# A change to a kernel

A Trainium2 kernel in raw Bass. Each change is traced through the code before it is run; then its result is given, and at the end why.

## The inputs

From the reference program:

~~~python
kernel_name = 'mk_adj_preln_d2_adj_512_bb5bd6'
~~~

The reference program's inputs, by name, type and shape:

~~~text
x: float32 [64, 256, 512]
adj: float32 [64, 256, 256]
L0_gnn_Wq_w: float32 [512, 512]
L0_gnn_Wq_b: float32 [512]
L0_gnn_Wk_w: float32 [512, 512]
L0_gnn_Wk_b: float32 [512]
L0_gnn_Wv_w: float32 [512, 512]
L0_gnn_Wv_b: float32 [512]
L1_gnn_W: float32 [512, 512]
L1_gnn_b: float32 [512]
~~~

## The kernel

This version passes the check below. Parts that the changes do not touch are left out, as marked.

~~~python
import concourse.bass as bass
from concourse import mybir
from contextlib import ExitStack
B, N, D = 64, 256, 512
P = 128
NT = N // P
DC = D // P
HD = D // 2
EPS = 1e-5
def gnn_program(nc, x, adj, wq, bq, wk, bk, wv, bv, w, b, out):
    fp32, f32r = mybir.dt.float32, mybir.dt.float32r
    ALU, ACT, AX = mybir.AluOpType, mybir.ActivationFunctionType, mybir.AxisListType
    ctx = ExitStack()
    with ctx:
        def sb(name, shape, dt=fp32):
            return ctx.enter_context(nc.sbuf_tensor(name, shape, dt))
        def sem(name):
            return ctx.enter_context(nc.semaphore(name))
        def sems(name, n=2):
            return [sem(f"{name}{k}") for k in range(n)]
        m_hi, m_lo = sb("m_hi", [P, DC, D], f32r), sb("m_lo", [P, DC, D], f32r)
        with nc.sbuf_tensor("wt", [P, 7, 2, HD + 2], fp32) as wt:
            pass
        wt_lo, wt_hi = sb("wt_lo", [P, 7, 2, HD + 2], f32r), sb("wt_hi", [P, 7, 2, HD + 2], f32r)
        c_cols = sb("c_cols", [P, 4, 2, 2])
        w_hi, w_lo = sb("w_hi", [P, DC, D], f32r), sb("w_lo", [P, DC, D], f32r)
# ... lines 27 to 35 left out
        adj_in = sb("adj_in", [P, NT, N])
        adj_blocks = sb("adj_blocks", [P, NT, N])
        dn_row = sb("dn_row", [P, N])
# ... lines 39 to 41 left out
        h_dram = nc.dram_tensor("h_scratch", (N, D), fp32, kind="Internal").ap()
        h_blocks, ht = sb("h_blocks", [P, DC, N]), sb("ht", [P, DC, N])
        ht_hi, ht_lo = sb("ht_hi", [P, DC, N], f32r), sb("ht_lo", [P, DC, N], f32r)
# ... lines 45 to 47 left out
        g_hi, g_lo = sb("g_hi", [P, DC, N], f32r), sb("g_lo", [P, DC, N], f32r)
        adjt = sb("adjt", [P, NT, N])
        e = sb("e", [P, NT, N])
        p = sb("p", [P, NT, N])
        p_hi, p_lo = sb("p_hi", [P, NT, N], f32r), sb("p_lo", [P, NT, N], f32r)
        with nc.sbuf_tensor("v", [P, NT, 2, HD + 2], fp32) as v:
            pass
        v_lo, v_hi = sb("v_lo", [P, NT, 2, HD + 2], f32r), sb("v_hi", [P, NT, 2, HD + 2], f32r)
# ... lines 56 to 59 left out
        hat_hi, hat_lo = sb("hat_hi", [P, NT, N], f32r), sb("hat_lo", [P, NT, N], f32r)
        h1_hi, h1_lo = sb("h1_hi", [P, NT, D], f32r), sb("h1_lo", [P, NT, D], f32r)
        z_hi, z_lo = sb("z_hi", [P, DC, N], f32r), sb("z_lo", [P, DC, N], f32r)
# ... lines 63 to 67 left out
        adj_kept, unused_a = sb("adj_kept", [P, NT, N]), sb("unused_a", [P, NT, N])
# ... lines 69 to 79 left out
        ps = ctx.enter_context(nc.psum_tensor("ps", [P, 8, 512], fp32))
        G, Z, O1 = 0, 2, 4
        HT = (2, 4)
        O, O_LAST = (6, 2), (6, 0)
        VA, VB, VC, VD = 4, 5, 6, 7
# ... lines 85 to 88 left out
        B11, T3, B21, B22, T1, T2, T4 = range(7)
        S1, S2, S3, S4 = range(4)
        V1, V2, V3, V4, V5, V6, V7 = range(7)
# ... lines 92 to 99 left out
        w_hi_ready, w_lo_ready = sem("w_hi_ready"), sem("w_lo_ready")
# ... lines 101 to 115 left out
        ht_done, ht_hi_ready, ht_lo_ready = sems("ht_done"), sems("ht_hi_ready"), sems("ht_lo_ready")
        vk_ready = sems("vk_ready")
        g_done, g_hi_ready, g_lo_ready = sems("g_done"), sems("g_hi_ready"), sems("g_lo_ready")
        v_done, v_hi_ready, v_lo_ready = sems("v_done", 7), sems("v_hi_ready", 3), sems("v_lo_ready", 3)
        v_p1_ready, v_p5_ready, v_u2_ready, v_u3_ready = (
            sem("v_p1_ready"), sem("v_p5_ready"), sem("v_u2_ready"), sem("v_u3_ready"))
        v12_ready, v21_ready, v22_ready = sem("v12_ready"), sem("v21_ready"), sem("v22_ready")
        ht_sum_ready, ht_sum_hi_ready, ht_sum_lo_ready = (
            sem("ht_sum_ready"), sem("ht_sum_hi_ready"), sem("ht_sum_lo_ready"))
        s_done, e_ready, p_ready = sems("s_done"), sems("e_ready"), sems("p_ready")
        p_hi_ready, p_lo_ready = sems("p_hi_ready"), sems("p_lo_ready")
        rinv_ready, o_done = sems("rinv_ready"), sems("o_done")
        xb_ready, x1_ready = sem("xb_ready"), sems("x1_ready")
        hat_hi_ready, hat_ready, hat_lo_ready = sem("hat_hi_ready"), sem("hat_ready"), sem("hat_lo_ready")
        h1_ready, h1_lo_ready = sems("h1_ready"), sems("h1_lo_ready")
        z_done, z_hi_ready, z_lo_ready = sems("z_done"), sems("z_hi_ready"), sems("z_lo_ready")
        s_sum_ready, sd_ready, x1b_ready = sem("s_sum_ready"), sem("sd_ready"), sems("x1b_ready")
        o1_done, y_ready = sems("o1_done"), sems("y_ready")
        block = ctx.enter_context(nc.Block())
        def load_blocks(sp, graph):
            rows = graph.rearrange("(i r t q j) -> q r t i j", i=N // 32, r=32, t=NT, q=P // 32, j=32)
            for q in range(P // 32):
                sp.dma_start(adj_blocks[q * 32:(q + 1) * 32].rearrange("r t (i j) -> r t i j", j=32),
                             rows[q]).then_inc(blocks_loaded, 16)
        def load_h_blocks(sp):
            rows = h_dram.rearrange("(g r) (c q j) -> q r c g j", r=32, c=DC, q=P // 32, j=32)
            for q in range(P // 32):
                sp.dma_start(h_blocks[q * 32:(q + 1) * 32].rearrange("r c (g j) -> r c g j", j=32),
                             rows[q]).then_inc(h_blocks_loaded, 16)
        def halves(row):
            return row.rearrange("p (a n) -> p a n", a=2)
        def steps(eng, step):
            step(0, prev=False, main=False, ahead=True)
            step(1, prev=False, main=True, ahead=True)
            step(2, prev=True, main=True, ahead=True, older=False)
            step(3, prev=True, main=True, ahead=True, third=True)
            with eng.Fori(4, B - 1) as this:
                step(this, prev=True, main=True, ahead=True)
            step(B - 1, prev=True, main=True, ahead=True, second=False)
            step(B, prev=True, main=True, ahead=False, second=False)
            step(B + 1, prev=True, main=False, ahead=False, second=False)
        @block.sync
        def _(sp):
# ... lines 159 to 164 left out
            load_blocks(sp, adj.rearrange("g n m -> (g n m)")[0:N * N])
            sp.dma_start(w_in[:], w.rearrange("(c p) d -> p c d", p=P)).then_inc(w_loaded, 16)
            adj_flat, x_flat = adj.rearrange("g n m -> (g n m)"), x.rearrange("g n d -> (g n d)")
            def load_x(this):
                x_second = x_flat[bass.ds(sp.snap((this + 1) * (N * D)), N * D)]
                sp.dma_start(x_in[:], x_second.rearrange("(t p d) -> p t d", p=P, d=D)).then_inc(x_loaded, 16)
            def load_adj(this):
                adj_next = adj_flat[bass.ds(sp.snap(this * (N * N)), N * N)]
                sp.wait_ge(rsum_ready, this)
                sp.dma_start(adj_in[:], adj_next.rearrange("(t p n) -> p t n", p=P, n=N)).then_inc(adj_loaded, 16)
            def load_xb(this):
                x_this = x_flat[bass.ds(sp.snap((this - 1) * (N * D)), N * D)]
# ... lines 177 to 179 left out
            def step(this, prev, main, ahead, older=True, second=True, third=False):
                if prev and not older:
                    load_xb(this)
                if prev and ahead:
# ... lines 184 to 190 left out
                if prev and older:
                    for t in range(NT):
                        sp.wait_ge(y_ready[t], this - 2)
                        sp.dma_start(out[this - 3, t * P:(t + 1) * P, :], y[:, t, :]).then_inc(stored, 16)
                if main and ahead and not third:
                    load_adj(this)
                if prev and ahead:
# ... lines 198 to 218 left out
                if main and ahead:
                    sp.wait_ge(adjt_ready, this)
                    load_blocks(sp, adj_flat[bass.ds(sp.snap(this * (N * N)), N * N)])
# ... lines 222 to 226 left out
            sp.wait_ge(y_ready[0], B)
            sp.dma_start(out[B - 1, 0:P, :], y[:, 0, :]).then_inc(stored, 16)
            for a in range(2):
                sp.wait_ge(y_ready[1], B + a)
                sp.dma_start(out[B - 1, P:2 * P, a * HD:(a + 1) * HD], y[:, 1, a * HD:(a + 1) * HD]).then_inc(stored, 16)
            sp.wait_ge(stored, B * 16 * NT + 16)
        @block.gpsimd
        def _(pool):
# ... lines 235 to 258 left out
            def ht_sums(this):
# ... lines 260 to 263 left out
                pool.tensor_tensor(ht_sum[:, S3], a11, a21, ALU.subtract).then_inc(ht_sum_ready, 1)
                pool.wait_ge(ht_sum_ready, 4 * this - 3)
                pool.tensor_tensor(ht_sum[:, S2], ht_sum[:, S1], a11, ALU.subtract).then_inc(ht_sum_ready, 1)
                pool.wait_ge(ht_sum_ready, 4 * this - 1)
                pool.tensor_tensor(ht_sum[:, S4], a12, ht_sum[:, S2], ALU.subtract).then_inc(ht_sum_ready, 1)
            def ht_sums_low_half(this, k):
                pair = slice(2 * k, 2 * k + 2)
                pool.wait_ge(ht_sum_ready, 4 * this)
                pool.wait_ge(ht_sum_hi_ready, 2 * this - 1 + k)
                pool.tensor_tensor(ht_sum_lo[:, pair], ht_sum[:, pair], ht_sum_hi[:, pair].bitcast(fp32),
                                   ALU.subtract).then_inc(ht_sum_lo_ready, 1)
# ... lines 275 to 277 left out
            def diagonal_ones(graph, behind_ht_low):
                pool.wait_ge(adjt_ready, graph)
                pool.wait_ge(p_ready[1], graph)
                if behind_ht_low:
                    pool.wait_ge(ht_lo_ready[1], graph + 1)
# ... lines 283 to 286 left out
            def hat_low(graph, older):
                pool.wait_ge(hat_hi_ready, graph)
                if older:
                    pool.wait_ge(z_done[1], graph - 1)
                pool.tensor_tensor(hat_lo[:], adjt[:], hat_hi[:].bitcast(fp32), ALU.subtract).then_inc(hat_lo_ready, 1)
            def step(this, prev, main, ahead, older=True, second=True, third=False):
# ... lines 293 to 313 left out
                if main and prev:
# ... lines 315 to 321 left out
                    else:
                        pool.wait_ge(h1_lo_ready[1], this - 1)
                    x_with_bias(this)
                if ahead and not main:
# ... lines 326 to 331 left out
                if main and not prev:
                    x_power(this + 1)
                    pool.wait_ge(w_loaded, 16)
                    pool.tensor_copy(w_hi[:], w_in[:]).then_inc(w_hi_ready, 1)
# ... lines 336 to 339 left out
                if main and ahead:
                    pool.wait_ge(v_done[V3], this)
                    if prev and not older:
                        pool.wait_ge(ht_lo_ready[1], this + 1)
# ... lines 344 to 347 left out
        @block.scalar
        def _(act):
# ... lines 350 to 358 left out
            def m_high():
                for c in range(DC):
                    act.wait_ge(m_done, c + 1)
                    act.activation(m_hi[:, c, :], ps[:, W_BANKS[c], :], ACT.Copy).then_inc(m_hi_ready, 1)
# ... lines 363 to 367 left out
            def wt_high():
                act.wait_ge(c_cols_ready, 1)
                act.activation(wt_hi[:, B11:B21 + 1:2, :, HD:HD + 2], c_cols[:, 0:2], ACT.Copy)
                act.activation(wt_hi[:, T2:T4 + 1, :, HD:HD + 2], c_cols[:, 2:4], ACT.Copy).then_inc(wt_hi_ready, 1)
                for block in (B11, T2, T1, T4, B21, T3, B22):
                    if block == B11:
                        act.wait_ge(wvt_kept[0], 2)
                    elif block in (B21, B22):
                        act.wait_ge(wvt_kept[1], 2)
                    else:
                        act.wait_ge(t_ready, {T1: 1, T2: 2, T3: 3, T4: 4}[block])
                    act.activation(wt_hi[:, block, :, 0:HD], wt[:, block, :, 0:HD], ACT.Copy).then_inc(wt_hi_ready, 1)
            def keep_p1(this):
                act.wait_ge(v_done[V1], this)
                act.activation(v_p1[:], ps[:, VA, 0:HD + 2], ACT.Copy).then_inc(v_p1_ready, 1)
            def keep_p5(this):
                act.wait_ge(v_done[V5], this)
                act.activation(v_p5[:], ps[:, VC, 0:HD], ACT.Copy).then_inc(v_p5_ready, 1)
            def ht_sums_high(this):
                for k in range(2):
                    pair = slice(2 * k, 2 * k + 2)
                    act.wait_ge(ht_sum_ready, 4 * this - 1 + k)
                    act.activation(ht_sum_hi[:, pair], ht_sum[:, pair], ACT.Copy).then_inc(ht_sum_hi_ready, 1)
            def g_high(j, this):
                act.wait_ge(g_done[j], this)
                for m in range(2 * j, 2 * j + 2):
                    last = act.activation(g_hi[:, m, :], ps[:, G + j, m % 2 * N:m % 2 * N + N],
# ... lines 395 to 422 left out
            def z_high(graph):
                for j in range(2):
                    act.wait_ge(z_done[j], graph)
                    act.activation(z_hi[:, 2 * j:2 * j + 2, :].rearrange("p c n -> p (c n)"),
                                   ps[:, Z + j, :], ACT.Copy).then_inc(z_hi_ready[j], 1)
            def hat_high(this):
                act.wait_ge(hat_ready, this)
                act.activation(hat_hi[:], adjt[:], ACT.Copy).then_inc(hat_hi_ready, 1)
            def step(this, prev, main, ahead, older=True, second=True, third=False):
                if main and prev and not older:
                    ht_sums_high(this)
                if main and ahead and prev:
# ... lines 435 to 447 left out
                if prev:
                    if main and not older:
                        keep_p1(this)
                    for t in range(NT):
# ... lines 452 to 454 left out
                        act.activation(h1_hi[:, t, :], x1[:, t, :], ACT.Relu, scale=sc_1[:, t:t + 1],
                                       bias=nb_1[:, t:t + 1]).then_inc(h1_ready[t], 1)
# ... lines 457 to 463 left out
                if main:
# ... lines 465 to 473 left out
                    act.wait_ge(v_done[V2], this)
                    act.activation(v_hi[:, 0, 0, 0:HD], ps[:, VA, 0:HD], ACT.Copy).then_inc(v_hi_ready[0], 1)
# ... lines 476 to 484 left out
                    act.activation(v_hi[:, 0, 1, 0:HD], v[:, 0, 1, 0:HD], ACT.Copy).then_inc(v_hi_ready[1], 1)
                if ahead and not main:
# ... lines 487 to 490 left out
                    for j in range(2):
                        act.wait_ge(ht_ready[j], this + 1)
                        act.activation(ht_hi[:, 2 * j:2 * j + 2, :].rearrange("p c n -> p (c n)"),
                                       ht[:, 2 * j:2 * j + 2, :].rearrange("p c n -> p (c n)"),
                                       ACT.Copy).then_inc(ht_hi_ready[j], 1)
# ... lines 496 to 500 left out
                if prev and older and (ahead or not main):
                    z_high(this - 1)
                if main:
                    act.wait_ge(v21_ready, this)
                    act.wait_ge(v22_ready, this)
                    act.activation(v_hi[:, 1, :, 0:HD], v[:, 1, :, 0:HD], ACT.Copy).then_inc(v_hi_ready[2], 1)
                    if second and prev and older:
                        x_squares(this + 2)
                    for t in range(NT):
                        act.wait_ge(s_done[t], this)
                        act.wait_ge(vk_ready[t], this)
                        act.activation(e[:, t, :], ps[:, G + t, 0:N], ACT.Exp,
                                       bias=vk[:, t:t + 1]).then_inc(e_ready[t], 1)
                    for t in range(NT):
                        act.wait_ge(p_ready[t], this)
                        act.activation(p_hi[:, t, :], p[:, t, :], ACT.Copy).then_inc(p_hi_ready[t], 1)
                if main and not ahead:
                    z_high(this - 1)
                if main and ahead:
                    for j in range(2):
                        act.wait_ge(*((ht_ready[j], this + 1) if prev else (ht_done[j], this + 1)))
                        act.activation(ht_hi[:, 2 * j:2 * j + 2, :].rearrange("p c n -> p (c n)"),
                                       ht[:, 2 * j:2 * j + 2, :].rearrange("p c n -> p (c n)") if prev
                                       else ps[:, HT[1] + j, :],
                                       ACT.Copy).then_inc(ht_hi_ready[j], 1)
                if main and not prev:
                    hat_high(this)
                    act.wait_ge(ht_sum_ready, 4 * this)
                    for j in range(2):
                        act.wait_ge(ht_lo_ready[j], this + 1)
# ... lines 531 to 536 left out
        @block.vector
        def _(dve):
            dve.memset(ones[:], 1.0).then_inc(consts_ready, 1)
            dve.wait_ge(consts_ready, 1)
            dve.tensor_copy(v_hi[:, :, 0, HD:HD + 2], ones[:, 0:2 * NT].rearrange("p (t a) -> p t a", t=NT))
            dve.tensor_scalar(v_lo[:, :, 0, HD:HD + 2], ones[:, 0:2 * NT].rearrange("p (t a) -> p t a", t=NT),
# ... lines 543 to 559 left out
            def m_low():
                for c in range(DC):
                    dve.wait_ge(m_hi_ready, c + 1)
                    dve.tensor_tensor(m_lo[:, c, :], ps[:, W_BANKS[c], :], m_hi[:, c, :].bitcast(fp32),
# ... lines 564 to 575 left out
            def wt_sums():
                def half(block):
                    return wt[:, block, :, 0:HD]
                dve.wait_ge(wvt_kept[0], 2)
                dve.tensor_tensor(half(T1), half(T3), half(B11), ALU.subtract).then_inc(t_ready, 1)
# ... lines 581 to 583 left out
                dve.tensor_tensor(half(T2), half(B22), half(T1), ALU.subtract).then_inc(t_ready, 1)
                dve.tensor_tensor(half(T3), half(B22), half(T3), ALU.subtract).then_inc(t_ready, 1)
                dve.wait_ge(t_ready, 2)
                dve.tensor_tensor(half(T4), half(B21), half(T2), ALU.subtract).then_inc(t_ready, 1)
            def wt_low():
                dve.wait_ge(wt_hi_ready, 1)
                dve.tensor_tensor(wt_lo[:, B11:B21 + 1:2, :, HD:HD + 2], c_cols[:, 0:2],
                                  wt_hi[:, B11:B21 + 1:2, :, HD:HD + 2].bitcast(fp32), ALU.subtract)
                dve.tensor_tensor(wt_lo[:, T2:T4 + 1, :, HD:HD + 2], c_cols[:, 2:4],
                                  wt_hi[:, T2:T4 + 1, :, HD:HD + 2].bitcast(fp32), ALU.subtract).then_inc(wt_lo_ready, 1)
                dve.wait_ge(t_ready, 4)
                for k, block in enumerate((B11, T2, T1, T4, B21, T3, B22)):
                    dve.wait_ge(wt_hi_ready, k + 2)
                    dve.tensor_tensor(wt_lo[:, block, :, 0:HD], wt[:, block, :, 0:HD],
                                      wt_hi[:, block, :, 0:HD].bitcast(fp32), ALU.subtract).then_inc(wt_lo_ready, 1)
            def w_low(part):
                dve.wait_ge(w_hi_ready, 1)
                dve.tensor_tensor(w_lo[:, part], w_in[:, part], w_hi[:, part].bitcast(fp32),
                                  ALU.subtract).then_inc(w_lo_ready, 1)
            def g_low(j, this):
                dve.wait_ge(g_hi_ready[j], this)
                for m in range(2 * j, 2 * j + 2):
                    last = dve.scalar_tensor_tensor(
                        g_lo[:, m, :], ps[:, G + j, m % 2 * N:m % 2 * N + N], u_col[:, m:m + 1],
                        g_hi[:, m, :].bitcast(fp32), ALU.add, ALU.subtract)
                last.then_inc(g_lo_ready[j], 1)
            def value_u2(this):
                dve.wait_ge(v_done[V6], this)
                dve.wait_ge(v_p1_ready, this)
                dve.tensor_tensor(v_u2[:], ps[:, VB, 0:HD + 2], v_p1[:], ALU.add).then_inc(v_u2_ready, 1)
            def value_u3(this):
                dve.wait_ge(v_done[V7], this)
                dve.tensor_tensor(v_u3[:], ps[:, VB, 0:HD + 2], v_p1[:], ALU.add).then_inc(v_u3_ready, 1)
            def value_sums(this):
                dve.wait_ge(v_done[V4], this)
                dve.wait_ge(v_u3_ready, this)
                dve.tensor_tensor(v[:, 1, 0, 0:HD], ps[:, VD, 0:HD], v_u3[:, 0:HD], ALU.add).then_inc(v21_ready, 1)
                dve.scalar_tensor_tensor(vk[:, 1:2], ps[:, VD, HD:HD + 1], bb_col[:, 0:1], v_u3[:, HD:HD + 1],
                                         ALU.add, ALU.add).then_inc(vk_ready[1], 1)
                dve.wait_ge(v_done[V3], this)
# ... lines 624 to 627 left out
            def value_low(this):
                dve.wait_ge(v_hi_ready[0], this)
                dve.tensor_tensor(v_lo[:, 0, 0, 0:HD], ps[:, VA, 0:HD], v_hi[:, 0, 0, 0:HD].bitcast(fp32),
                                  ALU.subtract).then_inc(v_lo_ready[0], 1)
                dve.tensor_scalar(vk[:, 0:1], ps[:, VA, HD:HD + 1], bb_col[:, 0:1], None,
                                  ALU.add).then_inc(vk_ready[0], 1)
            def value_low_upper(this):
                dve.wait_ge(v_hi_ready[1], this)
                dve.tensor_tensor(v_lo[:, 0, 1, 0:HD], v[:, 0, 1, 0:HD], v_hi[:, 0, 1, 0:HD].bitcast(fp32),
                                  ALU.subtract).then_inc(v_lo_ready[1], 1)
            def value_low_lower(this):
                dve.wait_ge(v_hi_ready[2], this)
                dve.tensor_tensor(v_lo[:, 1, :, 0:HD], v[:, 1, :, 0:HD], v_hi[:, 1, :, 0:HD].bitcast(fp32),
                                  ALU.subtract).then_inc(v_lo_ready[2], 1)
# ... lines 642 to 651 left out
            def transpose_h(this):
                dve.wait_ge(h_blocks_loaded, (this - 1) * (16 * P // 32))
                dve.wait_ge(ht_sum_ready, 4 * this)
                for j in range(2):
                    dve.wait_ge(ht_hi_ready[j], this)
                    dve.wait_ge(ht_lo_ready[j], this)
                    dve.transpose(ht[:, 2 * j:2 * j + 2, :].rearrange("p c n -> p (c n)"),
                                  h_blocks[:, 2 * j:2 * j + 2, :].rearrange("p c n -> p (c n)")).then_inc(ht_ready[j], 1)
            def transpose_adjacency(this, prev):
                dve.wait_ge(blocks_loaded, this * (16 * P // 32))
                if prev:
                    dve.wait_ge(hat_lo_ready, this - 1)
# ... lines 664 to 671 left out
            def z_low(graph):
                for j in range(2):
                    dve.wait_ge(z_hi_ready[j], graph)
                    dve.tensor_tensor(z_lo[:, 2 * j:2 * j + 2, :].rearrange("p c n -> p (c n)"),
                                      ps[:, Z + j, :],
                                      z_hi[:, 2 * j:2 * j + 2, :].rearrange("p c n -> p (c n)").bitcast(fp32),
# ... lines 678 to 681 left out
            def h1_low(t, graph):
                dve.wait_ge(h1_ready[t], graph)
                dve.tensor_tensor(h1_lo[:, t, :], h1[:, t, :], h1_hi[:, t, :].bitcast(fp32),
                                  ALU.subtract).then_inc(h1_lo_ready[t], 1)
            def ht_low(graph, bank):
                for j in range(2):
                    dve.wait_ge(ht_hi_ready[j], graph)
                    dve.tensor_tensor(ht_lo[:, 2 * j:2 * j + 2, :].rearrange("p c n -> p (c n)"),
                                      ht[:, 2 * j:2 * j + 2, :].rearrange("p c n -> p (c n)") if bank is None
                                      else ps[:, bank + j, :],
                                      ht_hi[:, 2 * j:2 * j + 2, :].rearrange("p c n -> p (c n)").bitcast(fp32),
                                      ALU.subtract).then_inc(ht_lo_ready[j], 1)
            def result(t, graph, scale):
                dve.wait_ge(o1_done[t], graph)
                dve.wait_ge(x1b_ready[t], graph)
                dve.scalar_tensor_tensor(y[:, t, :], ps[:, O1 + t, :], scale[:, t:t + 1], x1b[:, t, :],
                                         ALU.mult, ALU.add).then_inc(y_ready[t], 1)
# ... lines 699 to 709 left out
            def keep_x1(t, graph, banks=O):
                bank = banks[t]
                dve.wait_ge(o_done[t], graph)
                dve.reciprocal(rinv[:, t:t + 1], ps[:, bank, HD:HD + 1]).then_inc(rinv_ready[t], 1)
                dve.wait_ge(rinv_ready[t], graph)
                dve.scalar_tensor_tensor(halves(x1[:, t, :]), ps[:, bank:bank + 2, 0:HD], rinv[:, t:t + 1],
# ... lines 716 to 731 left out
            def p_low(this):
                for t in range(NT):
                    dve.wait_ge(p_hi_ready[t], this)
                    dve.tensor_tensor(p_lo[:, t, :], p[:, t, :], p_hi[:, t, :].bitcast(fp32),
                                      ALU.subtract).then_inc(p_lo_ready[t], 1)
            def step(this, prev, main, ahead, older=True, second=True, third=False):
                if prev and not main:
                    dve.wait_ge(xb_ready, this - 1)
                    dve.wait_ge(dn_ready, this - 1)
                    keep_x1(0, this - 1, O_LAST)
                    last_variance(0, this - 1)
                    keep_x1(1, this - 1, O_LAST)
# ... lines 744 to 751 left out
                    dve.wait_ge(y_ready[0], this - 2)
                    dve.wait_ge(y_ready[1], this - 2)
                if prev and main:
# ... lines 755 to 762 left out
                    if older:
                        dve.wait_ge(y_ready[1], this - 2)
# ... lines 765 to 785 left out
                    if not older:
                        value_u2(this)
                        w_low(slice(0, 2))
# ... lines 789 to 808 left out
                if prev and not older:
# ... lines 810 to 812 left out
                    w_low(slice(2, DC))
                if prev and ahead and older:
# ... lines 815 to 817 left out
                if ahead and not main:
                    x_mean(this + 1)
                    x_variance(this + 1)
                    x_shift(this + 1)
                    for c in range(2):
                        dve.wait_ge(wvt_done, c + 1)
                        dve.tensor_copy(wt[:, B11:B11 + 2, c, 0:HD], halves(ps[:, WV_BANKS[c], :])).then_inc(wvt_kept[0], 1)
                    for j in range(2):
                        dve.wait_ge(ht_done[j], this + 1)
                        dve.tensor_copy(ht[:, 2 * j:2 * j + 2, :].rearrange("p c n -> p (c n)"),
                                        ps[:, HT[0] + j, :]).then_inc(ht_ready[j], 1)
                    transpose_adjacency(this + 1, False)
                    turn_dn(this + 1, False)
                if main:
                    if not prev:
                        x_shift(this + 1)
                    value_u3(this)
                    value_sums(this)
                    if not prev or older:
                        value_low(this)
                    if second and prev and older:
                        x_mean(this + 2)
                if prev and older and (ahead or not main):
                    z_low(this - 1)
                if prev and not main:
                    sums_of_l(this - 1, True)
                    dve.wait_ge(sd_ready, this - 1)
                    add_bias(0, this - 1)
                    add_bias(1, this - 1)
                if main:
                    value_low_upper(this)
                    value_low_lower(this)
                    if second and prev:
                        x_variance(this + 2)
                    dve.wait_ge(adjt_ready, this)
                    for t in range(NT):
                        dve.wait_ge(e_ready[t], this)
                        dve.tensor_tensor(p[:, t, :], e[:, t, :], adjt[:, t, :], ALU.mult).then_inc(p_ready[t], 1)
                    if second and prev and older:
                        x_shift(this + 2)
                    p_low(this)
                    if prev and not older:
                        transpose_h(this)
                        ht_low(this + 1, None)
                if main and not ahead:
                    z_low(this - 1)
                if main and not prev:
                    ht_low(this + 1, HT[1])
                if main and ahead and (not prev or older):
                    sums_of_l(this, prev)
                if main and ahead and prev and older:
                    ht_low(this + 1, None)
                if main and prev and not older:
                    x_shift(this + 2)
                    dve.wait_ge(xb_ready, this)
                    for t in range(NT):
                        keep_x1(t, this)
                        last = x1_stats(t, this)
                    last.then_inc(bn_1_done, 1)
                if ahead and not main:
                    ht_low(this + 1, HT[0])
                    m_low()
                    wt_sums()
                    x_mean(this + 2)
                    wt_low()
                if main and not prev:
                    x_mean(this + 2)
                if prev and main and ahead:
                    if older:
                        dve.wait_ge(stored, (this - 2) * (16 * NT))
                    result(0, this - 1, d)
                    result(1, this - 1, d)
                if prev and not main:
                    dve.wait_ge(stored, (this - 2) * (16 * NT))
                    result(0, this - 1, dn)
                    for a in range(2):
                        cols = slice(a * HD, (a + 1) * HD)
                        dve.wait_ge(o1_done[1], this - 1 + a)
                        dve.wait_ge(x1b_ready[1], this - 1)
                        dve.scalar_tensor_tensor(y[:, 1, cols], ps[:, O1 + 1 + a, cols], dn[:, 1:2], x1b[:, 1, cols],
                                                 ALU.mult, ALU.add).then_inc(y_ready[1], 1)
# ... lines 899 to 913 stand in the diff
                    pe.matmul(ps[:, WARM_BANK, 0:P], ones[:], ones[:], start=True, stop=True)
            def m_product(parts):
                for o in parts:
                    pe.wait_ge(wqk_loaded[o], 32)
                    for c in range(DC):
                        last = pe.matmul(ps[:, W_BANKS[c], :], wk_in[:, o, c * P:(c + 1) * P], wq_in[:, o, :],
                                         start=(o == 0), stop=(o == DC - 1))
                        if o == DC - 1:
                            last.then_inc(m_done, 1)
            def transpose_wv(parts):
                for c in parts:
                    for o in range(DC):
                        last = pe.transpose(ps[:, WV_BANKS[c], o * P:(o + 1) * P], wv_in[:, o, c * P:(c + 1) * P],
                                            ident[:])
                    last.then_inc(wvt_done, 1)
            def transpose_ht(this, bank):
                pe.wait_ge(h_ready[0], this)
                pe.wait_ge(h_ready[1], this)
                for c in range(DC):
                    for t in range(NT):
                        last = pe.transpose(ps[:, bank + c // 2, c % 2 * N + t * P:c % 2 * N + (t + 1) * P],
                                            h[:, t, c * P:(c + 1) * P], ident[:])
                    if c % 2:
                        last.then_inc(ht_done[c // 2], 1)
            def bias_products():
                pe.wait_ge(parts_ready, DC)
                pe.wait_ge(bb_part_ready, 1)
                for m in range(DC):
                    pe.matmul(ps[:, U_BANK, m:m + 1], u_part[:, m * P:(m + 1) * P], ones[:, 0:1],
                              start=True, stop=True)
                pe.matmul(ps[:, U_BANK, DC:DC + 1], ones[:], bb_part[:], start=True, stop=True)
                for m in range(DC):
# ... lines 946 to 954 stand in the diff
                def sums(k):
                    return ht_sum_hi[:, k], ht_sum_lo[:, k]
                def weights_ready(k):
                    if not prev:
                        pe.wait_ge(wt_lo_ready, k)
                upper, lower, whole = slice(0, P), slice(P, 2 * P), slice(0, P)
                if prev and older:
                    pe.wait_ge(y_ready[0], this - 2)
                    pe.wait_ge(y_ready[1], this - 2)
                if prev and not older:
                    pe.wait_ge(ht_ready[0], this)
# ... lines 966 to 974 stand in the diff
                value(V5, VC, sums(S1), whole, T1, HD)
                weights_ready(5)
                value(V4, VD, ht_rows(1), lower, T4, HD + 2)
                pe.wait_ge(v_p1_ready, this)
# ... lines 979 to 1054 stand in the diff
                if main and prev and ahead:
                    neighbours(this)
                if main:
                    scores(this)
                if main and not ahead:
                    neighbours(this)
                if ahead and not main:
                    warm_up()
                    m_product(range(DC - 1))
                    pe.wait_ge(ident_ready, 1)
                    pe.wait_ge(wv_loaded, 16)
                    transpose_wv(range(2))
                    transpose_ht(this + 1, HT[0])
                    m_product(range(DC - 1, DC))
                    pe.wait_ge(wvt_kept[0], 2)
                    bias_products()
                    pe.wait_ge(ht_lo_ready[0], this + 1)
                    pe.wait_ge(ht_lo_ready[1], this + 1)
                    transpose_wv(range(2, DC))
                    pe.wait_ge(m_lo_ready, DC)
                if main and ahead and not prev:
                    pe.wait_ge(v_lo_ready[0], this)
                    pe.wait_ge(vk_ready[0], this)
                    pe.wait_ge(v_u3_ready, this)
                    transpose_ht(this + 1, HT[1])
                    for k in range(15):
                        pe.matmul(ps[:, Z, 0:N], m_hi[:, 0, 0:P], m_hi[:, 0, 0:N], start=True, stop=True)
                if main and prev and ahead:
# ... lines 1083 to 1101 stand in the diff
                    first_result(1, this, older)
                if prev and not main:
                    last_graph(this - 1)
            steps(pe, step)
_INS = ["x", "adj", "L0_gnn_Wq_w", "L0_gnn_Wq_b", "L0_gnn_Wk_w", "L0_gnn_Wk_b", "L0_gnn_Wv_w", "L0_gnn_Wv_b",
        "L1_gnn_W", "L1_gnn_b"]
def kernel(**inputs):
    import numpy as _np
    import concourse.bacc as _bacc
    from concourse import mybir as _mybir
    from concourse.bass_utils import run_bass_kernel_spmd as _run
    nc = _bacc.Bacc("TRN2", target_bir_lowering=False, num_devices=1)
    arrays, args = {}, []
    for name in _INS:
        a = _np.ascontiguousarray(inputs[name])
        arrays[f"in_{name}_dram"] = a
        args.append(nc.dram_tensor(f"in_{name}_dram", a.shape, _mybir.dt.from_np(a.dtype), kind="ExternalInput").ap())
    out = nc.dram_tensor("out_dram", (B, N, D), _mybir.dt.float32, kind="ExternalOutput").ap()
    gnn_program(nc, *args, out)
    r = _run(nc, [arrays], core_ids=[0])
    return r.results[0]["out_dram"]
~~~

## The check

Each version is built for the chip and then run in the instruction-level simulator with its race detector on. The run must end, and the outputs must be finite and agree with the reference within bounds. A version can fail by a data race, a semaphore race, a deadlock, NaN or inf, wrong values, a read of memory that it has not written, or a refusal by the build. The simulator fills memory that was never written with NaN and refuses most reads of bytes that still belong to an earlier tile.

## Change 1, to the kernel above

~~~diff
--- before.py
+++ after.py
@@ -899,15 +899,11 @@
             steps(dve, step)
         @block.tensor
         def _(pe):
-            def product(dst, chunks, a, cols, b, first=True):
-                (a_hi, a_lo), (b_hi, b_lo) = a, b
+            def term(dst, chunks, a, cols, b, start=False, stop=False, check=True):
                 for c in range(chunks):
-                    pe.matmul(dst, a_hi[:, c, cols], b_hi[:, c, :], start=(first and c == 0), stop=False,
-                              skip_group_check=not first)
-                    pe.matmul(dst, a_hi[:, c, cols], b_lo[:, c, :], start=False, stop=False, skip_group_check=not first)
-                    end = pe.matmul(dst, a_lo[:, c, cols], b_hi[:, c, :], start=False, stop=(c == chunks - 1),
-                                    skip_group_check=not first)
-                return end
+                    last = pe.matmul(dst, a[:, c, cols], b[:, c, :], start=(start and c == 0),
+                                     stop=(stop and c == chunks - 1), skip_group_check=not check)
+                return last
             def warm_up():
                 pe.wait_ge(consts_ready, 1)
                 for k in range(9):
@@ -946,9 +942,14 @@
                     last = pe.matmul(ps[:, U_BANK, DC + 1 + m:DC + 2 + m], c_part[:, m * P:(m + 1) * P], ones[:, 0:1],
                                      start=True, stop=True)
                 last.then_inc(u_done, 1)
-            def value(k, bank, left, cols, block, width, first=True):
-                product(ps[:, bank, 0:width], 2, left, cols,
-                        (wt_hi[:, block, :, 0:width], wt_lo[:, block, :, 0:width]), first).then_inc(v_done[k], 1)
+            def value(k, bank, left, cols, block, width, first=True, sums_low=None):
+                dst, (left_hi, left_lo) = ps[:, bank, 0:width], left
+                right_hi, right_lo = wt_hi[:, block, :, 0:width], wt_lo[:, block, :, 0:width]
+                term(dst, 2, left_hi, cols, right_hi, start=first, check=first)
+                term(dst, 2, left_hi, cols, right_lo, check=first)
+                if sums_low is not None:
+                    pe.wait_ge(ht_sum_lo_ready, sums_low)
+                term(dst, 2, left_lo, cols, right_hi, stop=True, check=first).then_inc(v_done[k], 1)
             def values(this, prev, older):
                 def ht_rows(i):
                     return ht_hi[:, 2 * i:2 * i + 2, :], ht_lo[:, 2 * i:2 * i + 2, :]
@@ -966,9 +967,9 @@
                     pe.wait_ge(ht_ready[1], this)
                 weights_ready(2)
                 value(V1, VA, ht_rows(0), upper, B11, HD + 2)
-                pe.wait_ge(ht_sum_lo_ready, 2 * this - 1)
+                pe.wait_ge(ht_sum_hi_ready, 2 * this - 1)
                 weights_ready(3)
-                value(V6, VB, sums(S2), whole, T2, HD + 2)
+                value(V6, VB, sums(S2), whole, T2, HD + 2, sums_low=2 * this - 1)
                 if prev:
                     pe.wait_ge(x1_ready[0], this - 1)
                 weights_ready(4)
@@ -979,76 +980,96 @@
                 weights_ready(6)
                 value(V2, VA, ht_rows(1), upper, B21, HD + 2, first=False)
                 pe.wait_ge(v_u2_ready, this)
-                pe.wait_ge(ht_sum_lo_ready, 2 * this)
+                pe.wait_ge(ht_sum_hi_ready, 2 * this)
                 weights_ready(7)
-                value(V7, VB, sums(S3), whole, T3, HD, first=False)
+                value(V7, VB, sums(S3), whole, T3, HD, first=False, sums_low=2 * this)
                 pe.wait_ge(v_p5_ready, this)
                 weights_ready(8)
                 value(V3, VC, sums(S4), whole, B22, HD, first=False)
             def first_result(t, this, older):
+                dst, rows = ps[:, O1 + t, :], slice(t * P, (t + 1) * P)
+                if t == 0:
+                    pe.wait_ge(z_hi_ready[0], this - 1)
+                    pe.wait_ge(z_hi_ready[1], this - 1)
+                pe.wait_ge(*((vk_ready[0], this) if t == 0 else (v_u3_ready, this)))
+                term(dst, DC, z_hi, rows, w_hi, start=True)
+                if not older and t == 0:
+                    pe.wait_ge(w_lo_ready, 2)
+                term(dst, DC, z_hi, rows, w_lo)
                 if t == 0:
                     pe.wait_ge(z_lo_ready[0], this - 1)
                     pe.wait_ge(z_lo_ready[1], this - 1)
-                pe.wait_ge(*((vk_ready[0], this) if t == 0 else (v_u3_ready, this)))
-                if not older and t == 0:
-                    for j in range(2):
-                        pair = slice(2 * j, 2 * j + 2)
-                        pe.wait_ge(w_lo_ready, 1 + j)
-                        last = product(ps[:, O1 + t, :], 2, (z_hi[:, pair], z_lo[:, pair]), slice(0, P),
-                                       (w_hi[:, pair], w_lo[:, pair]), first=(j == 0))
-                else:
-                    last = product(ps[:, O1 + t, :], DC, (z_hi, z_lo), slice(t * P, (t + 1) * P), (w_hi, w_lo))
+                last = term(dst, DC, z_lo, rows, w_hi, stop=True)
                 last.then_inc(o1_done[t], 1)
             def neighbours(this):
-                pe.wait_ge(hat_lo_ready, this - 1)
-                pe.wait_ge(h1_lo_ready[1], this - 1)
+                pe.wait_ge(hat_hi_ready, this - 1)
+                pe.wait_ge(h1_ready[0], this - 1)
+                pe.wait_ge(h1_ready[1], this - 1)
                 for m in range(DC):
-                    cols = slice(m * P, (m + 1) * P)
-                    last = product(ps[:, Z + m // 2, m % 2 * N:m % 2 * N + N], NT,
-                                   (h1_hi, h1_lo), cols, (hat_hi, hat_lo))
+                    dst, cols = ps[:, Z + m // 2, m % 2 * N:m % 2 * N + N], slice(m * P, (m + 1) * P)
+                    term(dst, NT, h1_hi, cols, hat_hi, start=True)
+                    if m == 0:
+                        pe.wait_ge(hat_lo_ready, this - 1)
+                    term(dst, NT, h1_hi, cols, hat_lo)
+                    if m == 0:
+                        pe.wait_ge(h1_lo_ready[0], this - 1)
+                        pe.wait_ge(h1_lo_ready[1], this - 1)
+                    last = term(dst, NT, h1_lo, cols, hat_hi, stop=True)
                     if m % 2:
                         last.then_inc(z_done[m // 2], 1)
             def scores(this):
                 pe.wait_ge(g_lo_ready[1], this)
                 for t in range(NT):
-                    cols = slice(t * P, (t + 1) * P)
-                    product(ps[:, G + t, 0:N], DC,
-                            (g_hi, g_lo), cols, (ht_hi, ht_lo)).then_inc(s_done[t], 1)
+                    dst, cols = ps[:, G + t, 0:N], slice(t * P, (t + 1) * P)
+                    term(dst, DC, g_hi, cols, ht_hi, start=True)
+                    term(dst, DC, g_hi, cols, ht_lo)
+                    term(dst, DC, g_lo, cols, ht_hi, stop=True).then_inc(s_done[t], 1)
             def last_graph(graph):
-                pe.wait_ge(hat_lo_ready, graph)
+                def z_term(c, m, left, right, start=False, stop=False):
+                    return pe.matmul(ps[:, Z + m // 2, m % 2 * N:m % 2 * N + N], left[:, c, m * P:(m + 1) * P],
+                                     right[:, c, :], start=start, stop=stop, skip_group_check=True)
+                pe.wait_ge(hat_hi_ready, graph)
+                for c in range(NT):
+                    pe.wait_ge(h1_ready[c], graph)
+                    for m in range(DC):
+                        z_term(c, m, h1_hi, hat_hi, start=(c == 0 and m % 2 == 0))
+                    pe.wait_ge(hat_lo_ready, graph)
+                    for m in range(DC):
+                        z_term(c, m, h1_hi, hat_lo)
                 for c in range(NT):
                     pe.wait_ge(h1_lo_ready[c], graph)
                     for m in range(DC):
-                        cols = slice(m * P, (m + 1) * P)
-                        dst = ps[:, Z + m // 2, m % 2 * N:m % 2 * N + N]
-                        pe.matmul(dst, h1_hi[:, c, cols], hat_hi[:, c, :], start=(c == 0 and m % 2 == 0), stop=False,
-                                  skip_group_check=True)
-                        pe.matmul(dst, h1_hi[:, c, cols], hat_lo[:, c, :], start=False, stop=False,
-                                  skip_group_check=True)
-                        last = pe.matmul(dst, h1_lo[:, c, cols], hat_hi[:, c, :], start=False, stop=(c == NT - 1),
-                                         skip_group_check=True)
+                        last = z_term(c, m, h1_lo, hat_hi, stop=(c == NT - 1))
                         if c == NT - 1 and m % 2:
                             last.then_inc(z_done[m // 2], 1)
                 for t in range(NT):
+                    rows = slice(t * P, (t + 1) * P)
                     for a in range(1 + t):
                         cols = slice(a * HD, (a + 1) * HD) if t else slice(0, D)
+                        dst = ps[:, O1 + t + a, cols]
+                        pe.wait_ge(y_ready[t], graph - 1)
+                        for j in range(2):
+                            pair = slice(2 * j, 2 * j + 2)
+                            pe.wait_ge(z_hi_ready[j], graph)
+                            term(dst, 2, z_hi[:, pair], rows, w_hi[:, pair, cols], start=(j == 0))
+                            term(dst, 2, z_hi[:, pair], rows, w_lo[:, pair, cols])
                         for j in range(2):
                             pair = slice(2 * j, 2 * j + 2)
                             pe.wait_ge(z_lo_ready[j], graph)
-                            if j == 0:
-                                pe.wait_ge(y_ready[t], graph - 1)
-                            last = product(ps[:, O1 + t + a, cols], 2, (z_hi[:, pair], z_lo[:, pair]),
-                                           slice(t * P, (t + 1) * P), (w_hi[:, pair, cols], w_lo[:, pair, cols]),
-                                           first=(j == 0))
+                            last = term(dst, 2, z_lo[:, pair], rows, w_hi[:, pair, cols], stop=(j == 1))
                         last.then_inc(o1_done[t], 1)
             def step(this, prev, main, ahead, older=True, second=True, third=False):
                 if main:
-                    pe.wait_ge(ht_lo_ready[0], this)
-                    pe.wait_ge(ht_lo_ready[1], this)
+                    pe.wait_ge(ht_hi_ready[0], this)
+                    pe.wait_ge(ht_hi_ready[1], this)
                     for m in range(DC):
-                        cols = slice(m * P, (m + 1) * P)
-                        last = product(ps[:, G + m // 2, m % 2 * N:m % 2 * N + N], DC,
-                                       (m_hi, m_lo), cols, (ht_hi, ht_lo))
+                        dst, cols = ps[:, G + m // 2, m % 2 * N:m % 2 * N + N], slice(m * P, (m + 1) * P)
+                        term(dst, DC, m_hi, cols, ht_hi, start=True)
+                        term(dst, DC, m_lo, cols, ht_hi)
+                        if m == 0:
+                            pe.wait_ge(ht_lo_ready[0], this)
+                            pe.wait_ge(ht_lo_ready[1], this)
+                        last = term(dst, DC, m_hi, cols, ht_lo, stop=True)
                         if m % 2:
                             last.then_inc(g_done[m // 2], 1)
                     values(this, prev, older)
@@ -1083,19 +1104,31 @@
                     first_result(0, this, older)
                     first_result(1, this, older)
                 if main:
-                    pe.wait_ge(p_lo_ready[1], this)
+                    pe.wait_ge(p_hi_ready[0], this)
+                    pe.wait_ge(p_hi_ready[1], this)
                     if not prev:
                         pe.wait_ge(consts_ready, 2)
-                    for part in v_lo_ready:
+                    for part in v_hi_ready:
                         pe.wait_ge(part, this)
                     pe.wait_ge(v12_ready, this)
                     pe.wait_ge(v21_ready, this)
                     pe.wait_ge(vk_ready[1], this)
                     for t in range(NT):
                         cols = slice(t * P, (t + 1) * P)
-                        for a, width in enumerate((HD + 2, HD)):
-                            last = product(ps[:, (O if ahead else O_LAST)[t] + a, 0:width], NT, (p_hi, p_lo), cols,
-                                           (v_hi[:, :, a, 0:width], v_lo[:, :, a, 0:width]))
+                        halves_of_o = [(ps[:, (O if ahead else O_LAST)[t] + a, 0:width], v_hi[:, :, a, 0:width],
+                                        v_lo[:, :, a, 0:width]) for a, width in enumerate((HD + 2, HD))]
+                        for dst, right_hi, right_lo in halves_of_o:
+                            term(dst, NT, p_hi, cols, right_hi, start=True)
+                        if t == 0:
+                            for part in v_lo_ready:
+                                pe.wait_ge(part, this)
+                        for dst, right_hi, right_lo in halves_of_o:
+                            term(dst, NT, p_hi, cols, right_lo)
+                        if t == 0:
+                            pe.wait_ge(p_lo_ready[0], this)
+                            pe.wait_ge(p_lo_ready[1], this)
+                        for dst, right_hi, right_lo in halves_of_o:
+                            last = term(dst, NT, p_lo, cols, right_hi, stop=True)
                         last.then_inc(o_done[t], 1)
                 if main and not ahead:
                     first_result(0, this, older)
~~~

### Trace

1. The hunks in order:
- `product` (hi·hi, hi·lo, lo·hi per chunk) becomes `term`, one operand pair over all chunks.
- `value`: three terms, optional late wait on `ht_sum_lo_ready`; banks 4 to 7.
- `values`: V6 and V7 wait first on `ht_sum_hi_ready`.
- `first_result`: `z_hi_ready`, then w_lo, then `z_lo_ready`; banks 4, 5.
- `neighbours`: `hat_hi_ready`, `h1_ready[0..1]`, low halves later; banks 2, 3.
- `scores`: reordered terms only; banks 0, 1.
- `last_graph`: high terms first; banks 2, 3, then 4, 5, 6.
- `step`: the G product starts on `ht_hi_ready`; the attention product starts on `p_hi_ready` and `v_hi_ready`; banks 6, 7, then 2, 3 or 0, 1.

2. `term` flags. `start=(start and c == 0)`, `stop=(stop and c == chunks - 1)`. For G with DC=4 there are 12 matmuls: the first has start, the twelfth has stop. m=0 and m=1 share bank 0; the start of m=1 clears the bank's bits, but m=0 is already complete and only bits, not data, are cleared. V2, V7 and V3 pass `first=False`, so start is off and `check=False`; they add onto V1, V6 and V5 as before. Every use of `product` in the printed and diffed code is replaced.

3. Are interleaved groups safe? The attention product opens two destinations at once, `(O...)[t] + a`: banks 6 and 7, then 2 and 3 (last graph 0 and 1). Separate banks, so neither start clears the other's bits. In `last_graph`, `start=(c == 0 and m % 2 == 0)`: m=0 clears bank 2, m=1 finds clear bits in columns 256..511 and overwrites. m=2 and m=3 do the same in bank 3. Every later term is without start. The sum is h1_hi·hat_hi + h1_hi·hat_lo + h1_lo·hat_hi for both c, complete.

4. G product. The old `ht_lo_ready` wait also told PE that bank 0 was free of the previous Exp. Does `ht_hi_ready` say that? On the scalar queue Exp(this-1) increments `e_ready`, the vector multiply waits on it and increments `p_ready`, the scalar engine waits on `p_ready` before p_hi, and ht_hi follows. Exp is therefore ordered by semaphores before `ht_hi_ready`. `g_low` read G before `scores` through `g_lo_ready[1]`. The low wait comes at m=0 before the first ht_lo read, and before `values`. For step 2: `ht_low(2, HT[1])`, called in step 1, reads banks 4 and 5; V1 writes bank 4 only after that wait, plus the `ht_ready` waits of `prev and not older`. m_lo is covered by `m_lo_ready, DC` in step 0.

5. `values`. Graph 1: V6 waits `ht_sum_hi_ready` ≥ 1, runs S2 high, waits `ht_sum_lo_ready` ≥ 1, runs S2 low. The scalar k=0 conversion covers pair 0:2, that is S1 and S2, so V5 on S1 is covered in both halves. V7 waits 2 and 2 for pair S3, S4; V3 on S4 follows. Graph 10 gives 19 and 20. Bank 5 before V6: `y_ready[1], this - 2` is explicit for older steps; in step 2 the `ht_ready` and `ht_lo_ready` waits cover HT[1]. Bank 5 before V7: `v_u2_ready` remains in front. Closed.

6. `neighbours` writes banks 2 and 3, earlier read as O[1] by `keep_x1(1, this-1)`. The new gate is `h1_ready[1]`, incremented by the Relu that reads x1[:, 1]. x1 comes from `keep_x1`'s own read of the bank, so the bank read precedes it wherever the Relu's data is ordered; the Relu's own waits are in left-out lines, but its input dependence is untouched by the change. hat_lo is waited for before its first read, as are both h1_lo halves. `z_done` comes after the final low term, so overwrite protection based on it is unchanged.

7. `first_result`. Bank 4 is released by `vk_ready[0]`: `value_low` reads ps[VA] after `v_hi_ready[0]`, then vk is formed. Bank 5 is released by `v_u3_ready`. Both waits precede the first write. Z's readers are covered by `z_lo_ready` before the last term, so the later O write into banks 2 and 3 stays behind `z_low`.

8. Step 2 is special: who orders w_hi? The old code waited `w_lo_ready` ≥ 1 before reading w_hi, which implies `w_hi_ready`. Now `term(dst, DC, z_hi, rows, w_hi, start=True)` comes before `pe.wait_ge(w_lo_ready, 2)`. w_hi is written by gpsimd in step 1. Is there another chain? PE passes `ht_sum_lo_ready` ≥ 4 in V7 of step 2. That increment comes from a gpsimd subtraction for graph 2, which needs the graph 2 sums. Their call site is left out. They need the ht of graph 2, produced late in step 1, while w_hi stands in step 1's `main and not prev` block, ahead of the `v_done[V3]` wait. The Trainium skill, on GPSIMD, says each core starts N+1 only after finishing its share of N, so completion of the later instruction on all cores follows the copy. Vector gives a second likely chain: `w_low(slice(0, 2))` waits for `w_hi_ready` right after `value_u2`, and later vector increments reach PE. The exact place of step 2's `value_low` is left out. This is the least firmly shown point, though the ordering stands on the gpsimd chain. w_lo itself is fully waited for at 2, and no increment lies between the old waits for 1 and 2, so no cycle appears.

9. Attention product. Banks 6 and 7 are VC and VD. The VD readers are v21 and vk[1], both waited. The VC readers are p5, which PE waited for before V3, and the sum behind v12. v22 has no direct wait, but `v_hi_ready[2]` is incremented after `act.wait_ge(v22_ready, this)`. The removed `p_lo_ready[1]` order for `keep_x1(0, this-1)` is held by `x1_ready[0]` before V5. For t=1, banks 2/3 or 0/1 are written after the t=0 low waits; Exp's read of 0/1 is also behind `p_hi_ready`. The ones columns of v_hi and v_lo are behind `consts_ready, 2` on graph 1. v_lo and p_lo are waited before their first reads.

10. `last_graph`. z_lo(B-1) was waited in step B's `first_result`, so banks 2 and 3 are free. h1_hi[c] is gated per c, hat_lo before use, and h1_lo[c] in the second loop. Bank 4 is written after `y_ready[0], B-1`; banks 5 and 6 after `y_ready[1], B-1`. Bank 6 was O_LAST[0], whose reader `keep_x1(0)` feeds the h1 path PE has already waited on. `y_ready` now precedes the z waits. The vector queue itself waits `y_ready` ≥ B-1 before it reaches `z_low(B)`, so this forms no new cycle. z_lo is waited per j before its terms, and stop falls at j=1.

11. Overwrites of operands: `s_done`, `z_done`, `o_done`, `o1_done`, `g_done` and `v_done` all still sit on the last matmul of their groups. The Trainium skill says that matmuls start and complete in program order, so each covers all reads of high and low halves. Deadlock: the waits on high halves are met before those on low halves, which depend on them, so PE asks for nothing new. Only fp32 summation order changes in the values.

12. No fault was found. The riskiest new access is the step 2 read of w_hi ahead of the `w_lo_ready` wait, closed by gpsimd order into `ht_sum_lo_ready` ≥ 4. The forecast is a pass, with the left-out lines as the residual doubt.

Verdict before the run: it passes the check (chance of passing: 87 in 100).

### Result

The version passed the check. It also gave the right result on a Trainium2 chip.

## Why change 1 passed

A near version failed with a data race:

~~~text
RaceCondition: Single-core race (core 0)
READ(p_hi) without proper synchronization with prior op WRITE(p_hi) which is Activation instruction #54, but this READ is only synchronized with Activation instructions through #53.
Prior Instruction I-641 : ACT Activation wait:S[p_ready1]>=1 out=[dt.float32r@p_hi_set+256:[[512, 128], [1, 256]]] in=[dt.float32@p_set+256:[[512, 128], [1, 256]], 0, 1, 0] func=ActivationFunctionType.Copy  update:S[p_hi_ready1]++1
[cut]
~~~

From that version to this one:

~~~diff
--- before.py
+++ after.py
@@ -1106,4 +1106,5 @@
                 if main:
                     pe.wait_ge(p_hi_ready[0], this)
+                    pe.wait_ge(p_hi_ready[1], this)
                     if not prev:
                         pe.wait_ge(consts_ready, 2)
@@ -1117,5 +1118,4 @@
                         halves_of_o = [(ps[:, (O if ahead else O_LAST)[t] + a, 0:width], v_hi[:, :, a, 0:width],
                                         v_lo[:, :, a, 0:width]) for a, width in enumerate((HD + 2, HD))]
-                        pe.wait_ge(p_hi_ready[t], this)
                         for dst, right_hi, right_lo in halves_of_o:
                             term(dst, NT, p_hi, cols, right_hi, start=True)
@@ -1125,5 +1125,7 @@
                         for dst, right_hi, right_lo in halves_of_o:
                             term(dst, NT, p_hi, cols, right_lo)
-                        pe.wait_ge(p_lo_ready[t], this)
+                        if t == 0:
+                            pe.wait_ge(p_lo_ready[0], this)
+                            pe.wait_ge(p_lo_ready[1], this)
                         for dst, right_hi, right_lo in halves_of_o:
                             last = term(dst, NT, p_lo, cols, right_hi, stop=True)
~~~

The easiest place to break is the start of the attention product. `term` runs `for c in range(chunks)` and reads `a[:, c, cols]`. With `p_hi` and NT = 2, the output block t selects columns, while c selects the slice that the scalar engine writes as `p_hi[:, t, :]`. So even output block 0 reads both slices.

The passing version waits for `p_hi_ready[0]` and `pe.wait_ge(p_hi_ready[1], this)` before the first term. The near version waited only for `p_hi_ready[0]` and, inside the loop, `p_hi_ready[t]`. At t = 0 that names slice 0 twice. The message shows the gap: I-641 writes `p_hi_set+256` and increments `p_hi_ready1`. It is Activation instruction #54, and the read is synchronized only through #53. The reader is likely the c = 1 matmul of the t = 0 high term, since the matmul itself is cut from the message.

`p_lo_ready[t]` had the same flaw for `p_lo[:, 1]`. The message does not report it, so it was not run as a separate fault. The passing version waits for both low slices at t = 0.

The kernel before the change was protected by `pe.wait_ge(p_lo_ready[1], this)`, because `p_low` waits for each `p_hi_ready[t]` before it subtracts.

The deciding rule, from the message, is that a read must be synchronized with the write of its bytes. Which slices are read comes from the code.

The trace in hindsight. The forecast was right. Step 9 covered the decisive place but examined mainly bank release there. It states that "v_lo and p_lo are waited before their first reads" and never sets out that t = 0 reads `p_hi` slice 1, so the nearest danger was closed only by implication from step 1's list of waits. Step 8 placed the main risk at `w_hi` and rested on the left-out call site of `ht_sums`, and step 6 left the Relu's own waits unseen. The pass shows that the checker found no race at either place, without showing which chain orders them.

To carry over. When a matmul product is split into terms and its wait moves from low to high halves, check which index is the contraction chunk: every output block reads all chunks, so the first block needs waits that cover the writes of all slices, not only of the one that shares its loop number.
